# A change to a kernel

A Trainium2 kernel in Tile. Each change is traced through the code before it is run; then its result is given, and at the end why.

## The inputs

From the reference program:

~~~python
kernel_name = 'mk_cond_resid_d1_seqx_r4_8c6c49'
_drawn_inputs = setup_inputs
def setup_inputs(seed: int=0):
    np.random.seed(seed)
    _w = jnp.asarray
    def _rec_inputs():
        import jax
        import jax.numpy as jnp
        _rk = jax.random.key(seed)
        x = -0.0002928 + 1 * jax.random.normal(jax.random.fold_in(_rk, 1), (64, 64, 256), jnp.float32)
        _lenS = 64 - jax.random.randint(jax.random.fold_in(_rk, 7), (64,), 0, max(1, 64 // 4) + 1, jnp.int32)
        _lenS2 = 64 - jax.random.randint(jax.random.fold_in(_rk, 8), (64,), 0, max(1, 64 // 4) + 1, jnp.int32)
        cond_256 = -0.106481 + 1.03144 * jax.random.normal(jax.random.fold_in(_rk, 11), (64, 64), jnp.float32)
        return (x, cond_256)
    x, cond_256 = _rec_inputs()
    def _L0_cond_setup():
        import jax, jax.numpy as jnp
        import numpy as np
        TOP_K = 2
        EPS = 1e-06
        B, S, H, G, E, M = (2, 512, 256, 64, 8, 512)
        key = jax.random.key(seed)
        ks = jax.random.split(key, 16)
        s_h = 1.0 / np.sqrt(H)
        s_g = 1.0 / np.sqrt(G)
        s_m = 1.0 / np.sqrt(M)
        return {'x': jax.random.normal(ks[0], (B, S, H), jnp.float32), 'genre_embed': jax.random.normal(ks[1], (B, 1, G), jnp.float32), 'rms_w': jnp.ones((H,), jnp.float32), 'wg_W': jax.random.normal(ks[2], (H, E), jnp.float32) * s_h, 'wg_b': jnp.zeros((E,), jnp.float32), 'gg_W': jax.random.normal(ks[3], (G, E), jnp.float32) * s_g, 'gg_b': jnp.zeros((E,), jnp.float32), 'W1': jax.random.normal(ks[4], (E, H, M), jnp.float32) * s_h, 'b1': jnp.zeros((E, M), jnp.float32), 'W2': jax.random.normal(ks[5], (E, M, M), jnp.float32) * s_m, 'b2': jnp.zeros((E, M), jnp.float32), 'W3': jax.random.normal(ks[6], (E, M, H), jnp.float32) * s_m, 'b3': jnp.zeros((E, H), jnp.float32)}
    _L0_cond_all = _L0_cond_setup()
    _L0_cond_in = {k: v for k, v in _L0_cond_all.items() if k in ('rms_w', 'wg_W', 'wg_b', 'gg_W', 'gg_b', 'W1', 'b1', 'W2', 'b2', 'W3', 'b3')}
    del _L0_cond_all
    return {'x': x, 'cond_256': cond_256, 'L0_cond_rms_w': _L0_cond_in['rms_w'], 'L0_cond_wg_W': _L0_cond_in['wg_W'], 'L0_cond_wg_b': _L0_cond_in['wg_b'], 'L0_cond_gg_W': _L0_cond_in['gg_W'], 'L0_cond_gg_b': _L0_cond_in['gg_b'], 'L0_cond_W1': _L0_cond_in['W1'], 'L0_cond_b1': _L0_cond_in['b1'], 'L0_cond_W2': _L0_cond_in['W2'], 'L0_cond_b2': _L0_cond_in['b2'], 'L0_cond_W3': _L0_cond_in['W3'], 'L0_cond_b3': _L0_cond_in['b3']}
def setup_inputs(seed=0):
    import zlib
    import numpy as np
    out = dict(_drawn_inputs(seed))
    spreads = {'L0_cond_rms_w': (1.0, 0.2),
     'L0_cond_wg_b': (0.0, 0.1),
     'L0_cond_gg_b': (0.0, 0.1),
     'L0_cond_b1': (0.0, 0.32),
     'L0_cond_b2': (0.0, 0.1),
     'L0_cond_b3': (0.0, 0.1)}
    factors = {}
    for name, (base, spread) in spreads.items():
        noise = np.random.default_rng([zlib.crc32(name.encode()), seed]).standard_normal(out[name].shape)
        drawn = base * np.exp(spread * noise) if base else spread * noise
        out[name] = jnp.asarray(drawn.astype(out[name].dtype))
    for name, factor in factors.items():
        out[name] = (out[name] * factor).astype(out[name].dtype)
    return out
~~~

## The kernel

This version passes the check below. Lines that stand in the diff are not repeated here, as marked.

~~~python
from contextlib import ExitStack
import concourse.bass as bass
import concourse.tile as tile
from concourse import mybir
from concourse.bass import ts
from concourse.masks import make_identity
from concourse._compat import with_exitstack
F32 = mybir.dt.float32
F16 = mybir.dt.float16
I32 = mybir.dt.int32
AF = mybir.ActivationFunctionType
ALU = mybir.AluOpType
AX = mybir.AxisListType
EPS = 1e-6
BIG = 3.0e38
@with_exitstack
def kernel_body(
    ctx: ExitStack,
    tc: tile.TileContext,
    x: bass.AP,
    cond: bass.AP,
    rms_w: bass.AP,
    wg_W: bass.AP,
    wg_b: bass.AP,
    gg_W: bass.AP,
    gg_b: bass.AP,
    W1: bass.AP,
    b1: bass.AP,
    W2: bass.AP,
    b2: bass.AP,
    W3: bass.AP,
    b3: bass.AP,
    out: bass.AP,
):
    nc = tc.nc
    V = nc.vector
    P = 128
    B, S, H = x.shape
    G = cond.shape[1]
    E, _, M = W1.shape
    NT = B * S
    NI = NT // P
    TPB = 4
    NG = NI // TPB
    HC = H // P
    MC = M // P
    REP = P // B
    TOPK = 2
    NA = 8
    GA = NA // TPB
    NB = NI - NA
    BT = 128
    NPAIR = NT * TOPK
    NREST = (NPAIR - TOPK * BT + E * (BT - 1)) // BT
    NSURE = (NPAIR - E * BT) // BT
    GC = 16
    NCH = TOPK * NI // GC
    xrows = x.rearrange("b s h -> (b s) h")
    orows = out.rearrange("b s h -> (b s) h")
    xr = xrows.rearrange("(p i) h -> p i h", p=P)
    our = orows.rearrange("(p i) h -> p i h", p=P)
    cwdA = tc.dram_tile([NT, E], F32, name="cwdA")
    cwdR = tc.dram_tile([NT, E], F32, name="cwdR")
    const = ctx.enter_context(tc.tile_pool(name="const", bufs=1))
    wall = ctx.enter_context(tc.tile_pool(name="wall", bufs=1))
    psum = ctx.enter_context(tc.tile_pool(name="psum", bufs=1, space=bass.MemoryType.PSUM))
    PB = [psum.tile([P, 512], F32, tag=f"pb{k}", name=f"pb{k}") for k in range(8)]
    def buf(pool, shape, name, dt=F32):
        return pool.tile(shape, dt, tag=name, name=name)
    rings = {}
    def ring(pool, shape, tag, bufs, b, dt=F32):
        if tag not in rings:
            rings[tag] = [buf(pool, shape, f"{tag}_{k}", dt) for k in range(bufs)]
        return rings[tag][b % bufs]
    rwT = const.tile([P, HC], F32, name="rwT")
    nc.scalar.dma_start(rwT, rms_w.rearrange("(c p) -> p c", p=P))
    wg_in = const.tile([P, HC, E], F32, name="wg_in")
    nc.scalar.dma_start(wg_in, wg_W.rearrange("(c p) e -> p c e", p=P))
    cond_sb = const.tile([B, G], F32, name="cond_sb")
    nc.scalar.dma_start(cond_sb, cond)
    gg_sb = const.tile([G + 2, E], F32, name="gg_sb")
    nc.scalar.dma_start(gg_sb[0:G, :], gg_W)
# ... lines 83 to 90 stand in the diff
    w3a = wall.tile([P, E, MC, H], F32, name="w3a")
    big = wall.tile([P, NG - GA, TPB, H], F32, name="big")
    bigf = big.rearrange("p j k h -> p (j k h)")
    hid = wall.tile([P, 4, MC, BT], F32, name="hid")
    ident = const.tile([P, P], F32, name="ident")
    make_identity(nc, ident)
    ones = const.tile([P, P], F32, name="ones")
    nc.gpsimd.memset(ones, 1.0)
    rank = const.tile([P, E], F32, name="rank")
    nc.gpsimd.iota(rank, [[-1, E]], base=E, channel_multiplier=0, allow_small_or_imprecise_dtypes=True)
    tri = const.tile([P, P], F32, name="tri")
    nc.gpsimd.affine_select(
        out=tri, in_=ones, pattern=[[1, P]], compare_op=ALU.is_gt, fill=0.0, base=0, channel_multiplier=-1
    )
    seg = const.tile([P, E, NB], F32, name="seg")
    nc.gpsimd.memset(seg, 1.0)
    nc.gpsimd.memset(seg[:, :, 0:1], 0.0)
    segA = const.tile([P, E, NA], F32, name="segA")
    nc.gpsimd.memset(segA, 1.0)
    nc.gpsimd.memset(segA[:, :, 0:1], 0.0)
    iotx = const.tile([P, P, GC], F16, name="iotx")
# ... lines 112 to 117 stand in the diff
    tok16 = const.tile([P, NI], F16, name="tok16")
    idxA = const.tile([P, E], I32, name="idxA")
    idxR = const.tile([P, NREST], I32, name="idxR")
    ebt = const.tile([P, NREST], I32, name="ebt")
    nex = const.tile([P, 1], I32, name="nex")
    vT = const.tile([P, 2, E, MC], F32, name="vT")
# ... lines 124 to 131 stand in the diff
    def t3(name, n):
        return buf(gx, [P, n, E], name)
# ... lines 134 to 350 stand in the diff
        V.tensor_tensor_scan(endb, ones[:, 0:E], nbf, 0.0, ALU.mult, ALU.add)
        V.tensor_scalar(nex, endb[:, E - 1 : E], float(-NSURE), None, ALU.add)
# ... lines 353 to 373 stand in the diff
        lo16, hi16 = t2("lo16", N2, F16), t2("hi16", N2, F16)
        V.tensor_copy(sli, slf)
        V.tensor_scalar(sub, sli, P - 1, None, ALU.bitwise_and)
# ... lines 377 to 427 stand in the diff
    def index(b):
        return idxA[:, b : b + 1] if b < E else idxR[:, b - E : b - E + 1]
    def fetch(dst, src, b):
        nc.gpsimd.indirect_dma_start(
            out=dst,
            out_offset=None,
            in_=src,
            in_offset=bass.IndirectOffsetOnAxis(ap=index(b), axis=0),
            bounds_check=NT - 1,
            oob_is_err=False,
# ... lines 438 to 450 stand in the diff
        tp = PB[4][:, 0 : HC * BT].rearrange("p (c t) -> p c t", c=HC)
        for c in range(HC):
            nc.tensor.transpose(tp[:, c, :], g[:, ts(c, P)], ident)
        xTb = ring(run, [P, HC, BT], "xTb", 2, b)
        V.tensor_copy(xTb, tp)
        xT[b] = xTb
    st1 = bigf[:, 0 : HC * M].rearrange("p (c m) -> p c m", c=HC)
    st3 = bigf[:, HC * M : HC * M + MC * H].rearrange("p (c h) -> p c h", c=MC)
    st2 = bigf[:, HC * M + MC * H :].rearrange("p (s c m) -> p s c m", s=2, c=MC)
    def stage_1(b):
        if b < E:
            ww[b] = [w1a[:, b], vT[:, :, b, :], w2a[:, b], w3a[:, b]]
            return
        loads, (e,) = nc.values_load_multi_w_load_instructions(
            ebt[0:1, b - E : b - E + 1],
            engines=[mybir.EngineType.DVE],
            min_val=0,
            max_val=E - 1,
            skip_runtime_bounds_check_because="a count of E - 1 comparisons",
        )
        for ld in loads:
            tc.keep_in_program_order(ld)
        e = ex[b] = bass.ds(e, 1)
        w1 = st1
        bb = ring(run, [P, 2, MC], "bb", 3, b)
        V.tensor_copy(w1, w1a[:, e].rearrange("p e c m -> p (e c) m"))
        V.tensor_copy(bb.unsqueeze(2), vT[:, :, e])
        ww[b] = [w1, bb, None, None]
    def stage_2(b):
        if b < E:
            return
        w2 = st2[:, b % 2]
        V.tensor_copy(w2, w2a[:, ex[b]].rearrange("p e c m -> p (e c) m"))
        ww[b][2] = w2
    def stage_3(b):
        cg = cgs.pop(b)
        bc = ring(run, [P, H], "bc", 2, b)
        if b < E:
            cw, b3e = cg[:, b : b + 1], b3_sb[:, b, :]
        else:
            e = ex.pop(b)
            w3 = st3
            V.tensor_copy(w3, w3a[:, e].rearrange("p e c m -> p (e c) m"))
            ww[b][3] = w3
            cw = ring(run, [P, 1], "cw", 3, b)
            V.tensor_copy(cw, cg[:, e])
            b3e = b3_sb[:, e].rearrange("p e h -> p (e h)")
        V.tensor_scalar(bc, b3e, cw, None, ALU.mult)
        ww[b] += [cw, bc]
    def layer1(b):
        w1, bb = ww[b][0:2]
        xTb = xT.pop(b)
        h1 = hid[:, b % 2]
        for m in range(MC):
            ph = PB[m][:, 0:BT]
            for c in range(HC):
                nc.tensor.matmul(
                    ph, lhsT=w1[:, c, ts(m, P)], rhs=xTb[:, c, :], start=(c == 0), stop=(c == HC - 1)
                )
            nc.scalar.activation(h1[:, m, :], ph, AF.Relu, bias=bb[:, 0, m : m + 1])
        h1s[b] = h1
    def layer2(b):
        _, bb, w2 = ww[b][0:3]
        h1 = h1s.pop(b)
        h2 = hid[:, 2 + b % 2]
        for n in range(MC):
            ph = PB[n][:, 0:BT]
            for m in range(MC):
                nc.tensor.matmul(
                    ph, lhsT=w2[:, m, ts(n, P)], rhs=h1[:, m, :], start=(m == 0), stop=(m == MC - 1)
                )
            nc.scalar.activation(h2[:, n, :], ph, AF.Relu, bias=bb[:, 1, n : n + 1])
        h2s[b] = h2
    def layer3(b):
        w3, cw, bc = ww.pop(b)[3:6]
        h2 = h2s.pop(b)
        y = ring(run, [P, H], "y", 2, b)
        po = PB[5][:, 0:H]
        for n in range(MC):
            nc.tensor.matmul(po, lhsT=h2[:, n, :], rhs=w3[:, n, :], start=(n == 0), stop=(n == MC - 1))
        V.scalar_tensor_tensor(y, po, cw, bc, ALU.mult, ALU.add)
        add = nc.gpsimd.indirect_dma_start(
            out=orows,
            out_offset=bass.IndirectOffsetOnAxis(ap=index(b), axis=0),
            in_=y,
            in_offset=None,
            bounds_check=NT - 1,
            oob_is_err=False,
# ... lines 539 to 548 stand in the diff
                a.ins.name,
                mybir.DependencyInfo(mybir.DependencyClass.Sync, mybir.DependencyReason.DATA),
# ... lines 551 to 591 stand in the diff
        min_val=0,
# ... lines 593 to 599 stand in the diff
    kept = (ww, xT, h1s, h2s, ex, cgs)
    state = [{k: list(v) if isinstance(v, list) else v for k, v in d.items()} for d in kept]
    done = list(adds)
    for k in tc.Switch(nextra, NREST - NSURE + 1, hint="tail"):
        for d, old in zip(kept, state):
            d.clear()
            d.update({b: list(v) if isinstance(v, list) else v for b, v in old.items()})
        adds[:] = done
        for s in range(CUT, SURE + k + 2):
            step(s, SURE + k)
_INS = [
    "x", "cond_256", "L0_cond_rms_w", "L0_cond_wg_W", "L0_cond_wg_b", "L0_cond_gg_W", "L0_cond_gg_b",
    "L0_cond_W1", "L0_cond_b1", "L0_cond_W2", "L0_cond_b2", "L0_cond_W3", "L0_cond_b3",
]
_OUTS = [((64, 64, 256), "float32")]
def kernel(**inputs):
    import numpy as _np
    import concourse.bacc as _bacc
    import concourse.tile as _tile
    from concourse import mybir as _mybir
    from concourse.bass_utils import run_bass_kernel_spmd as _run
    nc = _bacc.Bacc("TRN2", target_bir_lowering=False, num_devices=1)
    arrays, args = {}, []
    for name in _INS:
        a = _np.ascontiguousarray(inputs[name])
        arrays[f"in_{name}_dram"] = a
        args.append(nc.dram_tensor(f"in_{name}_dram", a.shape, _mybir.dt.from_np(a.dtype), kind="ExternalInput").ap())
    for i, (shape, dtype) in enumerate(_OUTS):
        dt = _mybir.dt.from_np(_np.dtype(dtype))
        args.append(nc.dram_tensor(f"out_{i}_dram", shape, dt, kind="ExternalOutput").ap())
    with _tile.TileContext(nc) as tc:
        kernel_body(tc, *args)
    r = _run(nc, [arrays], core_ids=[0])
    got = tuple(r.results[0][f"out_{i}_dram"] for i in range(len(_OUTS)))
    return got[0]
~~~

## The check

Each version is built for the chip and then run in the instruction-level simulator with its race detector on. The run must end, and the outputs must be finite and agree with the reference within bounds. A version can fail by a data race, a semaphore race, a deadlock, NaN or inf, wrong values, a read of memory that it has not written, or a refusal by the build. The simulator fills memory that was never written with NaN and refuses most reads of bytes that still belong to an earlier tile. Tile gives a tile its slot at its first write; tiles of one tag take their slots in the order in which the code first writes them, while other ready work may be reordered; a deadlock over slots is found when the kernel is built. The race detector takes semaphore waits and drains, with what follows from them, as order. Queue order serves between TensorE's matmuls and transposes, except in the row-tile case below; on another engine it does not order a compute instruction's write after an earlier compute instruction's read, whatever the distance. It also counts as data races, when nothing orders them, two engines on one PSUM bank and 32-partition quadrant, reads included; two matmuls from different row tiles of one tiling mode into one bank and quadrant; and two Pool instructions in which different Q7 cores both read or both write the same 16 partitions, the cores being counted from each operand's start partition. A wait on an engine's compute instruction covers its earlier compute instructions. Most reads of SBUF or PSUM bytes last written under another tensor's name are refused, padding included.

## Change 1, to the kernel above

~~~diff
--- before.py
+++ after.py
@@ -83,8 +83,6 @@
     nc.scalar.dma_start(gg_sb[G : G + 1, :], gg_b.unsqueeze(0))
     nc.scalar.dma_start(gg_sb[G + 1 : G + 2, :], wg_b.unsqueeze(0))
     vecs = const.tile([2 * E * MC, P], F32, name="vecs")
-    nc.scalar.dma_start(vecs[0 : E * MC, :], b1.rearrange("e (c p) -> (e c) p", p=P))
-    nc.scalar.dma_start(vecs[E * MC : 2 * E * MC, :], b2.rearrange("e (c p) -> (e c) p", p=P))
     b3_sb = const.tile([P, E, H], F32, name="b3_sb")
     w1a = wall.tile([P, E, HC, M], F32, name="w1a")
     w2a = wall.tile([P, E, MC, M], F32, name="w2a")
@@ -112,6 +110,10 @@
     nc.gpsimd.iota(iotx, [[1, P], [0, GC]], base=0, channel_multiplier=0, allow_small_or_imprecise_dtypes=True)
     iot = const.tile([P, NREST], F32, name="iot")
     nc.gpsimd.iota(iot, [[1, NREST]], base=0, channel_multiplier=0, allow_small_or_imprecise_dtypes=True)
+    OFFA = NT // 2 - 4
+    assert OFFA % NI >= NA
+    toka = const.tile([P, NA], F32, name="toka")
+    nc.gpsimd.iota(toka, [[1, NA]], base=-OFFA, channel_multiplier=NI, allow_small_or_imprecise_dtypes=True)
     tokc = const.tile([P, NI], F32, name="tokc")
     nc.gpsimd.iota(tokc, [[1, NI]], base=-NT // 2, channel_multiplier=NI, allow_small_or_imprecise_dtypes=True)
     tokv = const.tile([P, NI], F32, name="tokv")
@@ -124,8 +126,6 @@
     xin = [big[:, j % (NG - GA)] for j in range(NG)]
     def load_x(j):
         nc.sync.dma_start(xin[j], xr[:, ts(j, TPB), :])
-    for j in range(NG - GA):
-        load_x(j)
     gx = ctx.enter_context(tc.tile_pool(name="gx", bufs=1))
     def t2(name, n, dt=F32):
         return buf(gx, [P, n], name, dt)
@@ -134,217 +134,252 @@
     def te(name, dt=F32):
         return buf(gx, [P, E], name, dt)
     cw8B = t3("cw8B", NI)
-    nc.gpsimd.memset(cw8B, 0.0)
-    nc.gpsimd.dma_start(cwdA.rearrange("(p i) e -> p i e", p=P)[:, NA:NI, :], cw8B[:, NA:NI, :])
-    warm = te("warm")
-    nc.scalar.activation(warm, ones[:, 0:E], AF.Sqrt)
-    wg_sb = gx.tile([P, HC, 32], F32, name="wg_sb")
-    V.memset(wg_sb, 0.0)
-    for c in range(HC):
-        V.tensor_scalar(wg_sb[:, c, 0:E], wg_in[:, c, :], rwT[:, c : c + 1], None, ALU.mult)
-    V.tensor_scalar(tokv, tokc, 0.0, None, ALU.is_ge)
-    V.tensor_tensor(tokv, tokv, tokc, ALU.add)
-    V.tensor_copy(tok16, tokv)
-    cps = PB[6][0:G, 0:B]
-    nc.tensor.transpose(cps, cond_sb, ident[:B, :B])
-    condT = gx.tile([G + 2, B, REP], F32, name="condT")
-    V.memset(condT[G : G + 2, :, :], 1.0)
-    for r in range(REP):
-        V.tensor_copy(condT[0:G, :, r], cps)
-    gps = PB[6][:, 64 : 64 + E]
-    nc.tensor.matmul(gps, lhsT=condT.rearrange("g b r -> g (b r)"), rhs=gg_sb, start=True, stop=True)
-    ggate = gx.tile([P, E], F32, name="ggate")
-    V.tensor_copy(ggate, gps)
-    ss = gx.tile([P, NI], F32, name="ss")
-    graw = gx.tile([P, NI, E], F32, name="graw")
-    tps = [0]
-    def squares(i):
-        sq = ring(gx, [P, H], "sq", 1, i)
-        nc.scalar.activation(sq, xin[i // TPB][:, i % TPB, :], AF.Square, accum_out=ss[:, i : i + 1])
-    def gates(j0, nq, evacs):
-        gT_ps = PB[3]
-        for q in range(nq):
-            j = j0 + q
-            for c in range(HC):
-                n = tps[0]
-                tps[0] += 1
-                tp = PB[n % 3]
-                for k in range(TPB):
-                    nc.tensor.transpose(tp[:, ts(k, P)], xin[j][:, k, ts(c, P)], ident)
-                xTc = hid[:, n % 2].rearrange("p c t -> p (c t)")
-                if evacs[c] == "V":
-                    V.tensor_copy(xTc, tp)
-                else:
-                    nc.scalar.copy(xTc, tp)
-                nc.tensor.matmul(
-                    gT_ps[32 * q : 32 * q + 32, :],
-                    lhsT=wg_sb[:, c, :],
-                    rhs=xTc,
-                    start=(c == 0),
-                    stop=(c == HC - 1),
-                )
+    warm, ggate = te("warm"), te("ggate")
+    wg_sb = buf(gx, [P, HC, 32], "wg_sb")
+    condT = buf(gx, [G + 2, B, REP], "condT")
+    ss = t2("ss", NI)
+    graw = t3("graw", NI)
+    gTs = buf(gx, [P, TPB * P], "gTs")
+    ohA = buf(gx, [P, P, GC], "ohA", F16)
+    sqs = {"A": buf(gx, [P, H], "sqA", F16), "V": buf(gx, [P, H], "sqV", F16)}
+    TB = [PB[k] for k in (0, 1, 2, 5)]
+    def squares(i, eng):
+        xi = xin[i // TPB][:, i % TPB, :]
+        if eng == "A":
+            nc.scalar.activation(sqs[eng], xi, AF.Square, accum_out=ss[:, i : i + 1])
+        else:
+            V.tensor_tensor_reduce(sqs[eng], xi, xi, 1.0, 0.0, ALU.mult, ALU.add, ss[:, i : i + 1])
+    def turn(j, c, n, eng):
+        tp, xTc = TB[n], hid[:, n].rearrange("p c t -> p (c t)")
+        for k in range(TPB):
+            nc.tensor.transpose(tp[:, ts(k, P)], xin[j][:, k, ts(c, P)], ident)
+        if eng == "V":
+            V.tensor_copy(xTc, tp)
+        else:
+            nc.scalar.copy(xTc, tp)
+    def gates(c, bufs):
+        for q, n in enumerate(bufs):
+            nc.tensor.matmul(
+                PB[3][32 * q : 32 * q + 32, :],
+                lhsT=wg_sb[:, c, :],
+                rhs=hid[:, n].rearrange("p c t -> p (c t)"),
+                start=(c == 0),
+                stop=(c == HC - 1),
+            )
+    def upright(nq):
         R = 32 * nq
-        gT = ring(gx, [P, TPB * P], "gTs", 1, 0)
-        V.tensor_copy(gT[0:R, :], gT_ps[0:R, :])
+        nc.scalar.copy(gTs[0:R, :], PB[3][0:R, :])
         gtp = PB[4][:, 0 : TPB * R].rearrange("p (k r) -> p k r", k=TPB)
         for k in range(TPB):
-            nc.tensor.transpose(gtp[:, k], gT[0:R, ts(k, P)], ident[0:R, 0:R])
-        V.tensor_copy(
-            graw[:, j0 * TPB : (j0 + nq) * TPB, :].rearrange("p (q k) e -> p q k e", q=nq),
-            gtp.rearrange("p k (q e) -> p q k e", q=nq)[:, :, :, 0:E],
-        )
-    def route(i0, i1, z):
-        n = i1 - i0
-        W = n * E
-        def over_e(t):
-            return t.unsqueeze(2).to_broadcast([P, n, E])
-        def over_i(t):
-            return t.unsqueeze(1).to_broadcast([P, n, E])
-        var, root, y, t, rstd = (t2(f"{a}{z}", n) for a in ("var", "root", "y", "t", "rstd"))
-        V.tensor_scalar(var, ss[:, i0:i1], 1.0 / H, EPS, ALU.mult, ALU.add)
-        nc.scalar.activation(root, var, AF.Sqrt)
-        V.reciprocal(y, root)
-        V.tensor_tensor(t, var, y, ALU.mult)
-        V.tensor_tensor(t, t, y, ALU.mult)
-        V.tensor_scalar(t, t, -0.5, 1.5, ALU.mult, ALU.add)
-        V.tensor_tensor(rstd, y, t, ALU.mult)
-        yield 7 * n
-        gate = t3(f"gate{z}", n)
-        V.tensor_tensor(gate, graw[:, i0:i1, :], over_e(rstd), ALU.mult)
-        yield W
-        V.tensor_tensor(gate, gate, over_i(ggate), ALU.add)
-        yield W
-        m1, m2, top = (t2(f"{a}{z}", n) for a in ("m1", "m2", "top"))
-        V.tensor_reduce(m1, gate, AX.X, ALU.max)
-        yield W
-        w = t3(f"w{z}", n)
-        nc.gpsimd.tensor_tensor(w, gate, over_e(m1), ALU.subtract)
-        nc.scalar.activation(w, w, AF.Exp)
-        def pick(g, m, sc):
-            V.tensor_tensor(sc, g, over_e(m), ALU.is_equal)
-            yield W
-            V.tensor_tensor(sc, sc, over_i(rank), ALU.mult)
-            yield W
-            V.tensor_reduce(top, sc, AX.X, ALU.max)
-            yield W
-            V.tensor_tensor(sc, sc, over_e(top), ALU.is_equal)
-            yield W
-        oh1, oh2 = t3(f"oh1{z}", n), t3(f"oh2{z}", n)
-        yield from pick(gate, m1, oh1)
-        left = t3(f"left{z}", n)
-        V.scalar_tensor_tensor(left, oh1, -BIG, gate, ALU.mult, ALU.add)
-        yield W
-        V.tensor_reduce(m2, left, AX.X, ALU.max)
-        yield W
-        yield from pick(left, m2, oh2)
-        mask, inc = buf(gx, [P, E, n], f"mask{z}"), buf(gx, [P, E, n], f"inc{z}")
-        V.tensor_tensor(mask.rearrange("p e i -> p i e"), oh1, oh2, ALU.add)
-        yield W
-        V.tensor_tensor_scan(
-            inc.rearrange("p e i -> p (e i)"),
-            (segA if n == NA else seg).rearrange("p e i -> p (e i)"),
-            mask.rearrange("p e i -> p (e i)"),
-            0.0,
-            ALU.mult,
-            ALU.add,
-        )
-        yield 2 * W
-        cnt = te(f"cnt{z}")
-        V.tensor_copy(cnt, inc[:, :, n - 1])
-        offp = PB[6][:, 128 : 128 + 2 * E].rearrange("p (a e) -> p a e", a=2)
-        nc.tensor.matmul(offp[:, 0, :], lhsT=tri, rhs=cnt, start=True, stop=True)
-        nc.tensor.matmul(offp[:, 1, :], lhsT=ones, rhs=cnt, start=True, stop=True)
-        off = buf(gx, [P, 2, E], f"off{z}")
-        V.tensor_copy(off, offp)
-        yield 100
-        def weights(cwd):
-            den, d2 = t2(f"den{z}", n), t2(f"d2{z}", n)
-            V.tensor_reduce(den, w, AX.X, ALU.add)
-            yield W
+            nc.tensor.transpose(gtp[:, k], gTs[0:R, ts(k, P)], ident[0:R, 0:R])
+        return gtp.rearrange("p k (q e) -> p q k e", q=nq)[:, :, :, 0:E]
+    class Part:
+        def __init__(self, z, i0, i1):
+            self.i0, self.i1, self.n, self.z = i0, i1, i1 - i0, z
+            n = self.n
+            self.t = {a: t2(f"{a}{z}", n) for a in ("var", "root", "y", "t", "rstd", "m1", "m2", "top", "den", "d2")}
+            self.gate, self.w = t3(f"gate{z}", n), t3(f"w{z}", n)
+            self.oh, self.pr = (buf(gx, [P, TOPK, n, E], f"{a}{z}") for a in ("oh", "pr"))
+            self.inc = buf(gx, [P, E, n], f"inc{z}")
+            self.seg = segA if z == "A" else seg
+            self.off = PB[6][:, 128 : 128 + 2 * E].rearrange("p (a e) -> p a e", a=2)
+            self.cw8 = cw8B[:, i0:i1, :] if z == "B" else t3("cw8A", n)
+        def over_e(self, t):
+            return t.unsqueeze(2).to_broadcast([P, self.n, E])
+        def over_i(self, t):
+            return t.unsqueeze(1).to_broadcast([P, self.n, E])
+        def norm(self):
+            var, root, y, t, rstd = (self.t[a] for a in ("var", "root", "y", "t", "rstd"))
+            V.tensor_scalar(var, ss[:, self.i0 : self.i1], 1.0 / H, EPS, ALU.mult, ALU.add)
+            nc.scalar.activation(root, var, AF.Sqrt)
+            V.reciprocal(y, root)
+            V.tensor_tensor(t, var, y, ALU.mult)
+            V.tensor_tensor(t, t, y, ALU.mult)
+            V.tensor_scalar(t, t, -0.5, 1.5, ALU.mult, ALU.add)
+            V.tensor_tensor(rstd, y, t, ALU.mult)
+        def choose(self, raw):
+            m1, m2, top = (self.t[a] for a in ("m1", "m2", "top"))
+            gate, left, rstd = self.gate, self.pr[:, 0], self.t["rstd"]
+            if raw is None:
+                V.tensor_tensor(gate, graw[:, self.i0 : self.i1, :], self.over_e(rstd), ALU.mult)
+            else:
+                q = raw.shape[1]
+                V.tensor_tensor(
+                    gate.rearrange("p (q k) e -> p q k e", q=q),
+                    raw,
+                    self.over_e(rstd).rearrange("p (q k) e -> p q k e", q=q),
+                    ALU.mult,
+                )
+            yield
+            V.tensor_tensor(gate, gate, self.over_i(ggate), ALU.add)
+            yield
+            for k, (g, m) in enumerate(((gate, m1), (left, m2))):
+                sc = self.oh[:, k]
+                V.tensor_reduce(m, g, AX.X, ALU.max)
+                yield
+                if k == 0:
+                    nc.gpsimd.tensor_tensor(self.w, gate, self.over_e(m1), ALU.subtract)
+                V.tensor_tensor(sc, g, self.over_e(m), ALU.is_equal)
+                yield
+                V.tensor_tensor(sc, sc, self.over_i(rank), ALU.mult)
+                yield
+                V.tensor_reduce(top, sc, AX.X, ALU.max)
+                yield
+                V.tensor_tensor(sc, sc, self.over_e(top), ALU.is_equal)
+                yield
+                if k == 0:
+                    V.scalar_tensor_tensor(left, sc, -BIG, gate, ALU.mult, ALU.add)
+                    yield
+        def count(self):
+            mask = self.pr[:, 1].rearrange("p i e -> p (i e)").rearrange("p (e i) -> p e i", e=E)
+            V.tensor_tensor(mask.rearrange("p e i -> p i e"), self.oh[:, 0], self.oh[:, 1], ALU.add)
+            V.tensor_tensor_scan(
+                self.inc.rearrange("p e i -> p (e i)"),
+                self.seg.rearrange("p e i -> p (e i)"),
+                mask.rearrange("p e i -> p (e i)"),
+                0.0,
+                ALU.mult,
+                ALU.add,
+            )
+        def totals(self):
+            cnt = self.inc[:, :, self.n - 1]
+            nc.tensor.matmul(self.off[:, 0, :], lhsT=tri, rhs=cnt, start=True, stop=True)
+            nc.tensor.matmul(self.off[:, 1, :], lhsT=ones, rhs=cnt, start=True, stop=True)
+        def pick(self, dst, vals):
+            V.tensor_tensor(self.pr, vals.unsqueeze(1).to_broadcast([P, TOPK, self.n, E]), self.oh, ALU.mult)
+            with nc.allow_low_precision(reason="one term of the sum is not 0, and ranks are exact"):
+                V.tensor_reduce(dst, self.pr, AX.X, ALU.add)
+        def exps(self):
+            d2 = self.t["d2"]
+            nc.scalar.activation(self.w, self.w, AF.Exp)
+            V.tensor_tensor(d2, self.t["m2"], self.t["m1"], ALU.subtract)
+            nc.scalar.activation(d2, d2, AF.Exp)
+        def weights(self):
+            den, d2 = self.t["den"], self.t["d2"]
+            V.tensor_reduce(den, self.w, AX.X, ALU.add)
             V.reciprocal(den, den)
-            V.tensor_tensor(d2, m2, m1, ALU.subtract)
-            nc.scalar.activation(d2, d2, AF.Exp)
             V.tensor_tensor(d2, d2, den, ALU.mult)
-            yield 3 * n
-            cw8, cwt = cw8B if n == NB else t3("cw8A", n), w
-            c8 = cw8[:, NI - n : NI, :] if n == NB else cw8
-            nc.gpsimd.tensor_tensor(c8, oh1, over_e(den), ALU.mult)
-            nc.gpsimd.tensor_tensor(cwt, oh2, over_e(d2), ALU.mult)
-            nc.gpsimd.tensor_tensor(c8, c8, cwt, ALU.add)
-            routed[z + "cw"] = cw8
-        routed[z] = (oh1, oh2, inc, off, weights, gate, left)
-    routed = {}
-    def extract(dst, slots, oh, tmp):
-        V.tensor_tensor(tmp, slots, oh, ALU.mult)
-        yield oh.shape[1] * E
-        V.tensor_reduce(dst, tmp, AX.X, ALU.add)
-        yield oh.shape[1] * E
-    def tokens(idx, tab, z, n):
-        a, b = t2(f"ia{z}", n), t2(f"ib{z}", n)
-        V.tensor_scalar(a, tab, 0.0, -1.0, ALU.is_gt, ALU.mult)
-        V.scalar_tensor_tensor(a, tab, float(NT // 2), a, ALU.add, ALU.add)
-        V.tensor_scalar(b, tab, 0.0, float(NT), ALU.is_equal, ALU.mult)
-        V.tensor_tensor(idx, a, b, ALU.add)
-    for i in range(NA):
-        squares(i)
-    gates(0, GA, "VV")
-    for j in range(NG - GA, NG):
-        load_x(j)
+        def spread(self, cwd, cw8, i0):
+            nc.gpsimd.tensor_tensor(self.cw8, self.oh[:, 0], self.over_e(self.t["den"]), ALU.mult)
+            nc.gpsimd.tensor_tensor(self.w, self.oh[:, 1], self.over_e(self.t["d2"]), ALU.mult)
+            nc.gpsimd.tensor_tensor(self.cw8, self.cw8, self.w, ALU.add)
+            nc.gpsimd.dma_start(cwd.rearrange("(p i) e -> p i e", p=P)[:, i0 : i0 + cw8.shape[1], :], cw8)
+    pA, pB = Part("A", 0, NA), Part("B", NA, NI)
+    lo16A = t2("lo16A", GC, F16)
+    mvA = buf(gx, [P, GC, E], "mvA", F16)
+    totA = te("totA")
+    sa, sb = t2("sa", NREST), t2("sb", NREST)
     def load_weights(e):
         nc.sync.dma_start(w1a[:, e], W1[e].rearrange("(c p) m -> p c m", p=P))
         nc.sync.dma_start(w2a[:, e], W2[e].rearrange("(c p) n -> p c n", p=P))
         nc.sync.dma_start(w3a[:, e], W3[e].rearrange("(c p) h -> p c h", p=P))
-    load_weights(0)
-    load_weights(1)
-    fillA = nc.sync.dma_start(our[:, 0:NA, :], xr[:, 0:NA, :])
-    load_weights(2)
-    nc.sync.dma_start(b3_sb, b3.unsqueeze(0).to_broadcast([P, E, H]))
-    for e in range(3, E):
-        load_weights(e)
-    fillB = nc.sync.dma_start(our[:, NA:NI, :], xr[:, NA:NI, :])
-    for _ in route(0, NA, "A"):
-        pass
-    oh1A, oh2A, incA, offA, weightsA, slotA, tmpA = routed["A"]
-    V.scalar_tensor_tensor(
-        slotA,
-        incA.rearrange("p e i -> p i e"),
-        -1.0,
-        offA[:, 0, :].unsqueeze(1).to_broadcast([P, NA, E]),
-        ALU.add,
-        ALU.add,
-    )
-    rkA = buf(gx, [P, TOPK, NA], "rkA")
-    lo16A = t2("lo16A", GC, F16)
-    mvA = buf(gx, [P, GC, E], "mvA", F16)
-    for k, oh in enumerate((oh1A, oh2A)):
-        for _ in extract(rkA[:, k, :], slotA, oh, tmpA):
+    fills = []
+    def first_part():
+        nc.scalar.activation(warm, ones[:, 0:E], AF.Sqrt)
+        V.memset(wg_sb, 0.0)
+        V.memset(condT[G : G + 2, :, :], 1.0)
+        nc.gpsimd.memset(cw8B, 0.0)
+        nc.gpsimd.dma_start(cwdA.rearrange("(p i) e -> p i e", p=P)[:, NA:NI, :], cw8B[:, NA:NI, :])
+        for j in range(NG - GA):
+            nc.sync.dma_start(xin[j], xr[:, ts(j, TPB), :])
+        nc.sync.dma_start(vecs[0 : E * MC, :], b1.rearrange("e (c p) -> (e c) p", p=P))
+        nc.sync.dma_start(vecs[E * MC : 2 * E * MC, :], b2.rearrange("e (c p) -> (e c) p", p=P))
+        cps = PB[6][0:G, 0:B]
+        nc.tensor.transpose(cps, cond_sb, ident[:B, :B])
+        for c in range(HC):
+            V.tensor_scalar(wg_sb[:, c, 0:E], wg_in[:, c, :], rwT[:, c : c + 1], None, ALU.mult)
+        for q in range(REP):
+            V.tensor_copy(condT[0:G, :, q], cps)
+        turn(0, 0, 0, "V")
+        turn(0, 1, 1, "A")
+        gps = PB[6][:, 64 : 64 + E]
+        nc.tensor.matmul(gps, lhsT=condT.rearrange("g b r -> g (b r)"), rhs=gg_sb, start=True, stop=True)
+        for i in range(TPB):
+            squares(i, "VVAA"[i])
+        turn(1, 0, 2, "V")
+        turn(1, 1, 3, "A")
+        for i in range(TPB):
+            squares(TPB + i, "VVAA"[i])
+        V.tensor_copy(ggate, gps)
+        gates(0, (0, 2))
+        gates(1, (1, 3))
+        pA.norm()
+        raw = upright(GA)
+        for j in range(NG - GA, NG):
+            nc.sync.dma_start(xin[j], xr[:, ts(j, TPB), :])
+        load_weights(0)
+        load_weights(1)
+        fills.append(nc.sync.dma_start(our[:, 0:NA, :], xr[:, 0:NA, :]))
+        load_weights(2)
+        nc.sync.dma_start(b3_sb, b3.unsqueeze(0).to_broadcast([P, E, H]))
+        for e in range(3, E):
+            load_weights(e)
+        fills.append(nc.sync.dma_start(our[:, NA:NI, :], xr[:, NA:NI, :]))
+        for q in range(4):
+            turn(GA + q, 0, q, "A")
+        gates(0, range(4))
+        for _ in pA.choose(raw):
             pass
-    V.tensor_copy(lo16A, rkA.rearrange("p k i -> p (k i)"))
-    ohA = hid[:, 2:4].rearrange("p a c t -> p (a c t)").bitcast(F16).rearrange("p (r g) -> p r g", g=GC)
-    V.tensor_tensor(ohA, iotx, lo16A.unsqueeze(1).to_broadcast([P, P, GC]), ALU.is_equal)
-    for k, oh in enumerate((oh1A, oh2A)):
-        V.tensor_tensor(mvA[:, ts(k, NA), :], oh, tokv[:, 0:NA].unsqueeze(2).to_broadcast([P, NA, E]), ALU.mult)
-    tabA = PB[7][:, 0:E]
-    for g in range(GC):
-        nc.tensor.matmul(tabA, lhsT=ohA[:, :, g], rhs=mvA[:, g, :], start=(g == 0), stop=(g == GC - 1))
-    tokens(idxA, tabA, "A", E)
-    for _ in weightsA(cwdA):
-        pass
-    nc.gpsimd.dma_start(cwdA.rearrange("(p i) e -> p i e", p=P)[:, 0:NA, :], routed["Acw"])
-    vps = PB[6][:, 256 : 256 + 2 * E * MC]
-    nc.tensor.transpose(vps, vecs, ident[: 2 * E * MC, : 2 * E * MC])
-    V.tensor_copy(vT.rearrange("p l e c -> p (l e c)"), vps)
-    gates(GA, 4, "AA")
-    for i in range(NA, NI):
-        squares(i)
-    gates(GA + 4, NG - GA - 4, "AA")
+        pA.count()
+        for q in range(2):
+            turn(GA + q, 1, q, "A")
+        pA.totals()
+        slot = pA.gate
+        V.scalar_tensor_tensor(
+            slot, pA.inc.rearrange("p e i -> p i e"), -1.0, pA.over_i(pA.off[:, 0, :]), ALU.add, ALU.add
+        )
+        pA.pick(lo16A.rearrange("p (k i) -> p k i", k=TOPK), slot)
+        V.tensor_tensor(ohA, iotx, lo16A.unsqueeze(1).to_broadcast([P, P, GC]), ALU.is_equal)
+        V.tensor_tensor(
+            mvA.rearrange("p (k i) e -> p k i e", k=TOPK),
+            pA.oh,
+            toka.unsqueeze(1).unsqueeze(3).to_broadcast([P, TOPK, NA, E]),
+            ALU.mult,
+        )
+        V.tensor_copy(totA, pA.off[:, 1, :])
+        for q in range(2, 4):
+            turn(GA + q, 1, q, "A")
+        gates(1, range(4))
+        raw = upright(4)
+        nc.scalar.copy(graw[:, NA : NA + 4 * TPB, :].rearrange("p (q k) e -> p q k e", q=4), raw)
+        tabA = PB[7][:, 0:E]
+        for g in range(GC):
+            nc.tensor.matmul(tabA, lhsT=ohA[:, :, g], rhs=mvA[:, g, :], start=(g == 0), stop=(g == GC - 1))
+        V.tensor_scalar(sa[:, 0:E], tabA, 0.0, float(NT), ALU.is_equal, ALU.mult)
+        V.scalar_tensor_tensor(idxA, tabA, float(OFFA), sa[:, 0:E], ALU.add, ALU.add)
+    def second_part():
+        j0 = GA + 4
+        for c in range(HC):
+            for q in range(2):
+                turn(j0 + q, c, 2 * c + q, "A")
+        for c in range(HC):
+            gates(c, (2 * c, 2 * c + 1))
+        raw = upright(2)
+        nc.scalar.copy(graw[:, j0 * TPB : NI, :].rearrange("p (q k) e -> p q k e", q=2), raw)
+        vps = PB[6][:, 256 : 256 + 2 * E * MC]
+        nc.tensor.transpose(vps, vecs, ident[: 2 * E * MC, : 2 * E * MC])
+        pA.exps()
+        V.tensor_copy(vT.rearrange("p l e c -> p (l e c)"), vps)
+        pA.weights()
+        pA.spread(cwdA, pA.cw8, 0)
+    mms = []
+    def table():
+        for lo, hi, g in mms:
+            nc.tensor.matmul(PB[7][:, 0:NREST], lhsT=lo, rhs=hi, start=(g == 0), stop=(g == TOPK * NI - 1))
+        mms.clear()
     def rest():
-        yield from route(NA, NI, "B")
-        oh1B, oh2B, incB, offB, weightsB, slotB, tmpB = routed["B"]
+        pB.norm()
+        yield 1500
+        for _ in pB.choose(None):
+            yield 420
+        pB.count()
+        yield 1100
+        yield None
+        pB.totals()
         more, mm, nbf, endb, base, offs = (te(a) for a in ("more", "mm", "nbf", "endb", "base", "offs"))
         nb_i = te("nb_i", I32)
-        V.tensor_scalar(more, offA[:, 1, :], float(-BT), 0.0, ALU.add, ALU.max)
-        V.tensor_tensor(mm, more, offB[:, 1, :], ALU.add)
+        V.tensor_scalar(more, totA, float(-BT), 0.0, ALU.add, ALU.max)
+        V.tensor_tensor(mm, more, pB.off[:, 1, :], ALU.add)
         V.tensor_scalar(nb_i, mm, float(BT - 1), None, ALU.add)
         V.tensor_scalar(nb_i, nb_i, BT.bit_length() - 1, None, ALU.arith_shift_right)
         V.tensor_copy(nbf, nb_i)
@@ -353,21 +388,20 @@
         V.tensor_tensor(base, endb, nbf, ALU.subtract)
         V.tensor_scalar(base, base, float(BT), None, ALU.mult)
         V.tensor_tensor(offs, base, more, ALU.add)
-        V.scalar_tensor_tensor(offs, offB[:, 0, :], -1.0, offs, ALU.add, ALU.add)
-        yield 700
-        V.tensor_tensor(
-            slotB, incB.rearrange("p e i -> p i e"), offs.unsqueeze(1).to_broadcast([P, NB, E]), ALU.add
-        )
-        yield NB * E
-        sl = buf(gx, [P, TOPK, NI], "sl")
-        low = t2("low", NA)
-        for k, (ohA_, ohB_) in enumerate(((oh1A, oh1B), (oh2A, oh2B))):
-            yield from extract(sl[:, k, NA:NI], slotB, ohB_, tmpB)
-            yield from extract(sl[:, k, 0:NA], base.unsqueeze(1).to_broadcast([P, NA, E]), ohA_, tmpA)
-            V.scalar_tensor_tensor(sl[:, k, 0:NA], rkA[:, k, :], float(-BT), sl[:, k, 0:NA], ALU.add, ALU.add)
-            V.tensor_scalar(low, rkA[:, k, :], float(BT), float(-4 * NPAIR), ALU.is_lt, ALU.mult)
-            V.tensor_tensor(sl[:, k, 0:NA], sl[:, k, 0:NA], low, ALU.add)
-            yield 300
+        V.scalar_tensor_tensor(offs, pB.off[:, 0, :], -1.0, offs, ALU.add, ALU.add)
+        yield 2200
+        slot = pB.gate
+        V.tensor_tensor(slot, pB.inc.rearrange("p e i -> p i e"), pB.over_i(offs), ALU.add)
+        yield 500
+        sl, rk, low = (buf(gx, [P, TOPK, m], a) for a, m in (("sl", NI), ("rk", NA), ("low", NA)))
+        pB.pick(sl[:, :, NA:NI], slot)
+        yield 1200
+        pA.pick(sl[:, :, 0:NA], pA.over_i(base))
+        V.tensor_copy(rk, lo16A.rearrange("p (k i) -> p k i", k=TOPK))
+        V.scalar_tensor_tensor(sl[:, :, 0:NA], rk, float(-BT), sl[:, :, 0:NA], ALU.add, ALU.add)
+        V.tensor_scalar(low, rk, float(BT), float(-4 * NPAIR), ALU.is_lt, ALU.mult)
+        V.tensor_tensor(sl[:, :, 0:NA], sl[:, :, 0:NA], low, ALU.add)
+        yield 1200
         slf = sl.rearrange("p k i -> p (k i)")
         N2 = TOPK * NI
         sli, sub = t2("sli", N2, I32), t2("sub", N2, I32)
@@ -377,51 +411,55 @@
         V.tensor_copy(lo16, sub)
         V.tensor_scalar(sli, sli, P.bit_length() - 1, None, ALU.arith_shift_right)
         V.tensor_copy(hi16, sli)
-        yield 500
-        tab = PB[7][:, 0:NREST]
-        LW, HW = P * GC // 2, NREST * GC // 2
-        for c in range(NCH):
-            cols = slice(c * GC, (c + 1) * GC)
-            b0 = (c % 2) * (LW + HW)
-            ohl = bigf[:, b0 : b0 + LW].bitcast(F16).rearrange("p (r g) -> p r g", g=GC)
-            ohh = bigf[:, b0 + LW : b0 + LW + HW].bitcast(F16).rearrange("p (t g) -> p t g", g=GC)
-            V.tensor_tensor(ohl, iotx, lo16[:, cols].unsqueeze(1).to_broadcast([P, P, GC]), ALU.is_equal)
-            yield P * GC // 2
-            V.tensor_tensor(
-                ohh, iotx[:, 0:NREST, :], hi16[:, cols].unsqueeze(1).to_broadcast([P, NREST, GC]), ALU.is_equal
-            )
-            yield NREST * GC // 2
-            i0 = c * GC % NI
-            V.tensor_tensor(
-                ohh, ohh, tok16[:, i0 : i0 + GC].unsqueeze(1).to_broadcast([P, NREST, GC]), ALU.mult
-            )
-            for g in range(GC):
-                nc.tensor.matmul(
-                    tab,
-                    lhsT=ohl[:, :, g],
-                    rhs=ohh[:, :, g],
-                    start=(c == 0 and g == 0),
-                    stop=(c == NCH - 1 and g == GC - 1),
-                )
-            yield NREST * GC // 2
-        tokens(idxR, tab, "R", NREST)
-        yield 600
+        yield 1000
+        pB.exps()
+        yield 200
+        pB.weights()
+        yield 800
+        nc.gpsimd.tensor_copy(cw8B[:, 0:NA, :], pA.cw8)
+        pB.spread(cwdR, cw8B, 0)
         ebf = t2("ebf", NREST)
-        ebc = rings["gTs"][0][:, 0 : NREST * (E - 1)].rearrange("p (t e) -> p t e", e=E - 1)
+        ebc = gTs[:, 0 : NREST * (E - 1)].rearrange("p (t e) -> p t e", e=E - 1)
         V.tensor_tensor(
             ebc,
             iot.unsqueeze(2).to_broadcast([P, NREST, E - 1]),
             endb[:, 0 : E - 1].unsqueeze(1).to_broadcast([P, NREST, E - 1]),
             ALU.is_ge,
         )
-        yield 600
+        yield 750
         V.tensor_reduce(ebf, ebc, AX.X, ALU.add)
         V.tensor_copy(ebt, ebf)
-        yield 700
-        yield from weightsB(cwdR)
-        cw8 = routed["Bcw"]
-        nc.gpsimd.tensor_copy(cw8[:, 0:NA, :], routed["Acw"])
-        nc.gpsimd.dma_start(cwdR.rearrange("(p i) e -> p i e", p=P), cw8)
+        yield 950
+        tab = PB[7][:, 0:NREST]
+        LW, HW = P * GC // 2, NREST * GC // 2
+        for c in range(NCH):
+            cols = slice(c * GC, (c + 1) * GC)
+            b0 = (c % 2) * (LW + 2 * HW)
+            ohl = bigf[:, b0 : b0 + LW].bitcast(F16).rearrange("p (r g) -> p r g", g=GC)
+            ohh = bigf[:, b0 + LW : b0 + LW + HW].bitcast(F16).rearrange("p (t g) -> p t g", g=GC)
+            ohv = bigf[:, b0 + LW + HW : b0 + LW + 2 * HW].bitcast(F16).rearrange("p (g t) -> p g t", g=GC)
+            V.tensor_tensor(ohl, iotx, lo16[:, cols].unsqueeze(1).to_broadcast([P, P, GC]), ALU.is_equal)
+            yield 1250
+            V.tensor_tensor(
+                ohh, iotx[:, 0:NREST, :], hi16[:, cols].unsqueeze(1).to_broadcast([P, NREST, GC]), ALU.is_equal
+            )
+            yield 750
+            i0 = c * GC % NI
+            V.tensor_tensor(
+                ohv.rearrange("p g t -> p t g"),
+                ohh,
+                tok16[:, i0 : i0 + GC].unsqueeze(1).to_broadcast([P, NREST, GC]),
+                ALU.mult,
+            )
+            for g in range(GC):
+                mms.append((ohl[:, :, g], ohv[:, g, :], c * GC + g))
+            yield 1300
+        yield None
+        V.tensor_scalar(sa, tab, 0.0, -1.0, ALU.is_gt, ALU.mult)
+        V.scalar_tensor_tensor(sa, tab, float(NT // 2), sa, ALU.add, ALU.add)
+        V.tensor_scalar(sb, tab, 0.0, float(NT), ALU.is_equal, ALU.mult)
+        V.tensor_tensor(idxR, sa, sb, ALU.add)
+        yield 800
     run = ctx.enter_context(tc.tile_pool(name="run", bufs=1))
     ww, xT, h1s, h2s, ex, cgs = {}, {}, {}, {}, {}, {}
     adds = []
@@ -438,13 +476,9 @@
         )
     def gather(b):
         g = ring(run, [P, H], "xg", 3, b)
-        if b < 3:
-            nc.gpsimd.memset(g, 0.0)
         fetch(g, xrows, b)
     def gather_cw(b):
         cg = cgs[b] = ring(run, [P, E], "cg", 3, b)
-        if b < 3:
-            nc.gpsimd.memset(cg, 0.0)
         fetch(cg, (cwdA if b < E else cwdR)[:, :], b)
     def transpose_x(b):
         g = rings["xg"][b % 3]
@@ -539,10 +573,10 @@
             compute_op=ALU.add,
         )
         if b < E:
-            tc.declare_no_dep(add.ins, fillB.ins, reason="the first E tiles hold tokens of the first part alone")
-        behind = [adds[-1]] if adds else [fillA]
+            tc.declare_no_dep(add.ins, fills[1].ins, reason="the first E tiles hold tokens of the first part alone")
+        behind = [adds[-1]] if adds else [fills[0]]
         if b == E:
-            behind.append(fillB)
+            behind.append(fills[1])
         for a in behind:
             tc.add_manual_dep(
                 add.ins,
@@ -551,41 +585,63 @@
                 reason="a token's row is read and written back",
             )
         adds.append(add)
-    def step(s, last):
-        if s + 2 < last:
+    def step(s, last, more=None):
+        late = s + 2 == E
+        if s + 2 < last and not late:
             gather(s + 2)
         if s < last:
             gather_cw(s)
-        if s < last:
             layer1(s)
         if s + 1 < last:
             transpose_x(s + 1)
             stage_1(s + 1)
+        if s == last:
+            layer3(s - 2)
+            stage_3(s - 1)
         if 1 <= s <= last:
             layer2(s - 1)
+        if more is not None:
+            more()
         if s + 1 < last:
             stage_2(s + 1)
-        if s >= 2:
+        if s >= 2 and s != last:
             layer3(s - 2)
-        if 1 <= s <= last:
+        if 1 <= s < last:
             stage_3(s - 1)
-    gather(0)
-    stage_1(0)
-    gather(1)
-    transpose_x(0)
-    other = rest()
+        if late:
+            gather(s + 2)
     SURE = E + NSURE
     CUT = SURE - 2
-    for s in range(E - 2):
-        step(s, SURE)
-        spent = 0
-        while spent < 4500:
-            cost = next(other, None)
-            if cost is None:
-                break
-            spent += cost + 80
-    for _ in other:
-        pass
+    for k in range(3):
+        nc.gpsimd.memset(ring(run, [P, H], "xg", 3, k), 0.0)
+        nc.gpsimd.memset(ring(run, [P, E], "cg", 3, k), 0.0)
+    V.tensor_scalar(tokv, tokc, 0.0, None, ALU.is_ge)
+    V.tensor_tensor(tokv, tokv, tokc, ALU.add)
+    V.tensor_copy(tok16, tokv)
+    with tc.manual_schedule():
+        first_part()
+        gather(0)
+        gather(1)
+        second_part()
+        stage_1(0)
+        transpose_x(0)
+        for i in range(NA, NI):
+            squares(i, "AV"[i % 2])
+        other = rest()
+        def routing(ns):
+            while ns > 0:
+                c = next(other, None)
+                if c is None:
+                    break
+                ns -= c
+        def finish():
+            for c in other:
+                if c is None:
+                    table()
+        routing(2000)
+        for s in range(E - 1):
+            table()
+            step(s, SURE, more=lambda: routing(4600) if s < E - 2 else finish())
     ENGS = (mybir.EngineType.PE, mybir.EngineType.DVE, mybir.EngineType.Activation, mybir.EngineType.Pool)
     nextra = nc.values_load(
         nex[0:1, 0:1],
@@ -593,7 +649,7 @@
         max_val=NREST - NSURE,
         skip_runtime_bounds_check_because="the tiles behind the first E are NSURE to NREST",
     )
-    for s in range(E - 2, CUT):
+    for s in range(E - 1, CUT):
         if s == CUT - 1:
             tc.switch_hint({e: nextra for e in ENGS}, NREST - NSURE + 1, "tail")
         step(s, SURE)
~~~

### Trace

1. The hunks in order.
- H1 drops the two `vecs` loads on scalar.
- H2 adds `toka` and `OFFA`.
- H3 drops the early x loads.
- H4 rewrites the head: `turn`, `gates`, `upright`, class `Part`, `first_part`, `second_part`, the deferred list `mms` with `table`, and the head of `rest`. It touches PB[0..7], `hid`, new gx tiles, and `sa`/`sb`.
- H5 and H6 alter the middle and end of `rest`: `sl`, `rk`, `low`, `ohv` in `bigf`.
- H7 drops the memsets inside the gathers.
- H8 uses `fills`.
- H9 reorders `step` and adds `late`, `more` and `manual_schedule`.
- H10 starts the static loop at E-1.

2. Constants: NT=4096, NI=32, NG=8, GA=2, NA=8, NB=24, E=8, HC=2, MC=4. NREST = (8192-256+1016)//128 = 69, NSURE = 56, NCH = 4, SURE = 64, CUT = 62.

3. Who loads `vecs`? Two `nc.sync.dma_start(vecs[...])` in `first_part` cover rows 0:32 and 32:64. The transpose `vps` comes in `second_part`, so both writers precede it. `vT` is copied there before `stage_1(0)` and `layer1(0)`.

4. `toka[p,i]` = 32p+i-2044. Can a real token give 0? 2044 % 32 = 28 and i < 8, so never. The range is -2044 to 2027, exact in F16. An empty slot has `tabA` = 0 and gives 2044+4096 = 6140, above NT-1, so the gather skips it. A token gives toka+2044 = 32p+i. Slots of 128 and up match nothing in `iotx`.

5. x loads. `xin[j]` is `big[:, j % 6]`. Loads 0 to 5 come first in `first_part`. Loads 6 and 7 reuse slots 0 and 1 after the turns and squares of j=0,1 were issued, an overlap that Tile tracks. `squares(8..31)` reads j=2..7 after all loads.

6. The gates. First trip: turns put j0c0, j0c1, j1c0, j1c1 in `hid` 0,1,2,3. `gates(0,(0,2))` and `gates(1,(1,3))` pick matching c. Middle trip: j=2..5, c=0 in bufs 0..3, then c=1 in the same bufs after `gates(0, range(4))`. Last trip: j=6,7 use n=2c+q, and the gates take (2c,2c+1). Correct.

7. Now up to four accumulation groups are open at once in PB[3]. Does one `start` clear another? Group q writes partitions 32q to 32q+31, one quadrant each. The Trainium skill's PSUM page says the clear covers the bank in the written quadrants alone, and that groups in different quadrants are independent. Between c=0 and c=1 nothing else writes PB[3], since `TB` is PB 0,1,2,5, `upright` uses PB[4] and `totals` PB[6]. The partial sums survive.

8. PB[4] is read directly by `choose(raw)`. The next `upright(4)` is traced after that read, so the write waits. `raw` is [P,2,4,8] with one PSUM operand, and the other is SBUF. The slot computation also has one PSUM input, `pA.off`. `offs` and `mm` have one each. Each is legal. `w` on Pool reads only SBUF.

9. Reuse inside `Part`. `pr[:,0]` is `left` and `pr[:,1]` is the mask, used up by the scan before `pick` writes `pr`. `gate` becomes the slot after Pool subtracts m1 into `w`; that is a tracked WAR. `totA` is copied before `pB.totals` rewrites PB[6]. `exps`, `weights` and `spread` give oh1*den + oh2*exp(m2-m1)*den, as before. `spread` overwrites `w`, after `den` was reduced. `pick` reduces into F16 ranks up to 1024, exact, inside `allow_low_precision`.

10. `squares` writes F16 copies with F32 sums in `ss`. The ScalarE table page adds fp32 results into the accumulator. The Vector form also has an F32 destination; whether its sum takes the rounded element the Trainium skill does not say, but that would be an error near 3e-5. Each column of `ss` has one writer, and all 32 are written.

11. The deferred list is the sharp point: `mms` keeps views of `ohl` and `ohv`, while chunk c+2 reuses chunk c's half. Could it overwrite before `table()`? The costs run as follows.
- `routing(2000)`: 1500, 420, 420, stop. Eleven of 13 choose yields are left.
- s=0: 11*420 = 4620, stop.
- s=1: 1100, then None, stop.
- s=2: 2200, 500, 1200, 1200, stop.
- s=3: 1000, 200, 800, 750, 950, then ohl0 1250, stop.
- s=4: ohh0, ohv0, ohl1, ohh1, ohv1 (total 5350), stop. Chunks 0 and 1 are pending.
- s=5: `table()` flushes both, then ohl2, ohh2, ohv2, ohl3, ohh3. Chunk 2 is pending.
- s=6: `table()` flushes 2. `finish` does ohv3, then None calls `table()` with g=48..63, where stop is 63.

No half is rewritten with unflushed matmuls. `sa` reads `tab` after the last matmul.

12. Does `bigf` hold this? b0 is 0 or 1024+2*552 = 2128, ending at 4256 of 6144. `st1` to `st3` are first written for b=8, at s=7, after the table. `ebc` needs 483 of 512 in `gTs`.

13. `gather(8)` needs `idxR`. At s=6, `late` is true and the gather stands at the end, after `finish`. `stage_1(8)` at s=7 reads `ebt`, traced earlier. `gather_cw(8)` at s=8 follows the `cwdR` write on Pool's queue, with a tracked DRAM dependency. The static loop from 7 goes on with no step missed.

14. `step` at s == last: `layer3(s-2)` pops its entry, `stage_3(s-1)` refills `st3` after that read, and `layer2(s-1)` still finds `ww[b][0:3]`. At last+1 only `layer3(last-1)` runs, and its entry has six parts. Good for every Switch arm.

15. Ring memsets now precede `manual_schedule` and cover all three `xg` and `cg` buffers, so skipped rows are zero, later stale but finite. Their scatter is skipped as well.

16. Fills: `fills[0]` is rows 0:NA and `fills[1]` the rest. The A tiles touch only i < 8. Both are appended before the first add.

17. Space, in bytes per partition at 32-byte padding. wall: 163840. const: 17312. gx: 10176 of heads, Part A 2368, Part B 6336, `lo16A`/`mvA`/`totA`/`sa`/`sb` 896, `rest` 1664, together 21440. run: 9504. The total is 212096 against about 212,800, leaving about 700. It fits, narrowly.

18. `manual_schedule`: could trace order deadlock? Each dependency points backwards in trace order and every tile has its own tag, so no cycle appears. The DMAs on sync wait only for earlier work. Its exact handling is the builder's and is not printed.

19. Weighing: no fault found. The riskiest new access is the delayed read of `ohl`/`ohv`, closed by the `table()` at the head of each step with the 4600 budget. What remains is the margin of about 700 bytes and the builder's treatment of the manual schedule. The forecast is a pass.

Verdict before the run: it passes the check (chance of passing: 80 in 100).

### Result

The version deadlocked.

~~~text
DeadlockException: Deadlock detected!
Tile ohA_136 (needed by I-343, InstTensorTensor from kernel.py::332) is waiting for a slot of tag 'ohA' (without tag= or offset=, a tile's tag is its name) of pool 'gx' (bufs=1); all of that tag's slots are held by ohA_151.
If the tiles on a line above must be live at the same time, raise bufs= for their tag or give some of them another tag.
  line 686, in kernel: with _tile.TileContext(nc) as tc:
~~~

## Trying a fix

The message says that `ohA_136` waits for the one slot of tag `ohA` in pool `gx`, held by `ohA_151`. `buf` uses the name as the tag. The change creates `ohA = buf(gx, [P, P, GC], "ohA", F16)`, the one-hot of low ranks. Later `Part("A", 0, NA)` builds `self.oh` with `f"{a}{z}"`, which for "oh" and "A" is also `ohA`. `pA.choose` writes `pA.oh` first, so that takes the slot. The comparison with `iotx` then needs the slot, but `pA.oh` is still read later, by `mvA`, by `pA.pick` in `rest` and by `spread`. That write cannot wait for readers that stand behind it in the manual order. The two tiles are live together, so the repair here supplies distinct tags. Renaming the one-hot leaves the pattern of names in `Part` whole; no other printed `gx` names collide.

~~~diff
--- before.py
+++ after.py
@@ -141,5 +141,5 @@
     graw = t3("graw", NI)
     gTs = buf(gx, [P, TPB * P], "gTs")
-    ohA = buf(gx, [P, P, GC], "ohA", F16)
+    ohA = buf(gx, [P, P, GC], "ohlA", F16)
     sqs = {"A": buf(gx, [P, H], "sqA", F16), "V": buf(gx, [P, H], "sqV", F16)}
     TB = [PB[k] for k in (0, 1, 2, 5)]
~~~

With tags `ohlA` and `ohA` each tile has its own slot, so this wait vanishes. The separate slot for `pA.oh` costs 512 bytes per partition. The total of step 17 already counts both tiles: 212096 of about 212,800, leaving about 700. The risks are that narrow margin and a second fault in the manual order or in the simulation, neither of which this run reached. No arithmetic or order changes, so a pass is more likely than not. Chance of passing: 77 in 100.

The patched version passed the check.

The run confirms that distinct tags end the deadlock and that the space and the manual order hold in the simulator; the patched version was not run on a chip. The patch cures the fault: it adds no order and gives up no part of the change, only the shared slot. Renaming the buffer that `Part` builds as `self.oh` would mend it as well.

## Why change 1 failed

The rule that decides the case is Tile's: tiles of one tag share its `bufs` slots, so a tag with one buffer holds one live tile. Before the change the names could not meet: the one-hot was a view of `hid[:, 2:4]` with no tag of its own, and the masks were `oh1A` and `oh2A`. The build stops while it orders instructions, so there is no program.

The trace in hindsight. Step 18 went wrong: "every tile has its own tag, so no cycle appears". The tags were never listed. Nor does each dependency point backwards: the wait for the slot points to readers of `pA.oh` that stand later in the manual order. Expanding `f"{a}{z}"` for "A" gives `ohA`, `prA` and the ten small names, and the first equals a literal name earlier in the same pool.

Step 17 passed over the same clue. Its gx sum counts 4096 bytes for the one-hot buffer inside the 10176 of heads and another 512 for `oh` inside Part A's 2368, as if they were two slots. One tag gets one slot of the larger size, so on that step's own figures the total of 212096 is 512 too high for the failing version and fits the patched version.

Step 9 followed the reuse of `gate`, `pr` and `w` but not how long `pA.oh` stays live. Recounted, the 13 yields of `choose` and the routing budgets of step 11 hold. Step 12 is loose on one point, without effect: `st3` is first written by `stage_3(8)` at s=9, not at s=7.

To carry over. When a change builds tile names from format strings in a pool with `bufs=1`, expand every name and compare it with the literal names in that pool. For any match, check whether the tile that is written first is still read after the other's first write.
